# A change to a kernel

A Trainium2 kernel in Tile. Each change is traced through the code before it is run; then its result is given, and at the end why.

## The reference

~~~python
import numpy as np
import jax
import jax.numpy as jnp
def _softmax(x, axis=-1):
    return jax.nn.softmax(x, axis=axis)
def _gelu(x):
    return jax.nn.gelu(x, approximate=True)
def _silu(x):
    return jax.nn.silu(x)
def _sigmoid(x):
    return jax.nn.sigmoid(x)
def _layernorm(x, axis=-1, eps=1e-5):
    m = jnp.mean(x, axis=axis, keepdims=True)
    v = jnp.var(x, axis=axis, keepdims=True)
    return (x - m) / jnp.sqrt(v + eps)
def _scatter_add(tgt, idx, src, axis=0):
    return tgt.at[idx].add(src)
def _segment_sum(src, seg, n):
    return jax.ops.segment_sum(src, seg, n)
kernel_name = 'mk_conv_preact_d1_conv_nchw512_2eafdf'
def setup_inputs(seed: int = 0):
    np.random.seed(seed)
    _w = jnp.asarray
    def _rec_inputs():
        import jax
        import jax.numpy as jnp
        _gk = jax.random.key(seed)
        x = -0.0002928 + 1 * jax.random.normal(jax.random.fold_in(_gk, 1), (8, 512, 32, 32), jnp.float32)
        return x
    x = _rec_inputs()
    def _L0_conv_setup():
        import jax, jax.numpy as jnp
        import numpy as np
        B, C1, C2, N, F, HEADS, E = (8, 512, 512, 2, 32, 4, 0.5)
        C = int(C2 * E)
        HD = C // HEADS
        BN_EPS = 0.001
        def conv2d(x, w, pad):
            return jax.lax.conv_general_dilated(x, w, (1, 1), [(pad, pad), (pad, pad)], dimension_numbers=('NCHW', 'OIHW', 'NCHW'))
        def bn_eval(x, p):
            g, b, m, v = p
            s = (g / jnp.sqrt(v + BN_EPS))[:, None, None]
            return (x - m[:, None, None]) * s + b[:, None, None]
        def cbs(x, w, p, pad):
            return jax.nn.silu(bn_eval(conv2d(x, w, pad), p))
        def bot_attention(x, qkv_w, rw, rh):
            b, c, h, w = x.shape
            hw = h * w
            qkv = conv2d(x, qkv_w, 0).reshape(b, 3, HEADS, HD, hw)
            q, k, v = (qkv[:, 0], qkv[:, 1], qkv[:, 2])
            r = (rw + rh).reshape(1, HEADS, HD, hw)
            logits = jnp.einsum('bhdi,bhdj->bhij', q, k + r) * HD ** (-0.5)
            a = jax.nn.softmax(logits, axis=-1)
            out = jnp.einsum('bhij,bhdj->bhdi', a, v)
            return out.reshape(b, c, h, w)
        key = jax.random.key(seed)
        ks = iter(jax.random.split(key, 32))
        def nrm(shape, s=0.05):
            return jax.random.normal(next(ks), shape, jnp.float32) * s
        def bnp(cc):
            return jnp.stack([1.0 + 0.1 * jax.random.normal(next(ks), (cc,), jnp.float32), 0.1 * jax.random.normal(next(ks), (cc,), jnp.float32), 0.1 * jax.random.normal(next(ks), (cc,), jnp.float32), 0.5 + jax.random.uniform(next(ks), (cc,), jnp.float32)])
        return {'x': jax.random.normal(next(ks), (B, C1, F, F), jnp.float32), 'cv1_w': nrm((2 * C, C1, 1, 1)), 'cv1_bn': bnp(2 * C), 'cv2_w': nrm((C2, (2 + N) * C, 1, 1)), 'cv2_bn': bnp(C2), 'm_cv1_w': nrm((N, C, C, 3, 3)), 'm_cv1_bn': jnp.stack([bnp(C) for _ in range(N)]), 'm_qkv_w': nrm((N, 3 * C, C, 1, 1)), 'm_rw': jax.random.normal(next(ks), (N, 1, HEADS, HD, 1, F), jnp.float32), 'm_rh': jax.random.normal(next(ks), (N, 1, HEADS, HD, F, 1), jnp.float32), 'm_cv2_w': nrm((N, C, C, 1, 1)), 'm_cv2_bn': jnp.stack([bnp(C) for _ in range(N)])}
    _L0_conv_all = _L0_conv_setup()
    _L0_conv_in = {k: v for k, v in _L0_conv_all.items() if k in ('cv1_w', 'cv1_bn', 'cv2_w', 'cv2_bn', 'm_cv1_w', 'm_cv1_bn', 'm_qkv_w', 'm_rw', 'm_rh', 'm_cv2_w', 'm_cv2_bn', )}
    del _L0_conv_all
    return {
        "x": x,
        "L0_conv_cv1_w": _L0_conv_in["cv1_w"],
        "L0_conv_cv1_bn": _L0_conv_in["cv1_bn"],
        "L0_conv_cv2_w": _L0_conv_in["cv2_w"],
        "L0_conv_cv2_bn": _L0_conv_in["cv2_bn"],
        "L0_conv_m_cv1_w": _L0_conv_in["m_cv1_w"],
        "L0_conv_m_cv1_bn": _L0_conv_in["m_cv1_bn"],
        "L0_conv_m_qkv_w": _L0_conv_in["m_qkv_w"],
        "L0_conv_m_rw": _L0_conv_in["m_rw"],
        "L0_conv_m_rh": _L0_conv_in["m_rh"],
        "L0_conv_m_cv2_w": _L0_conv_in["m_cv2_w"],
        "L0_conv_m_cv2_bn": _L0_conv_in["m_cv2_bn"],
    }
def reference(x, L0_conv_cv1_w, L0_conv_cv1_bn, L0_conv_cv2_w, L0_conv_cv2_bn, L0_conv_m_cv1_w, L0_conv_m_cv1_bn, L0_conv_m_qkv_w, L0_conv_m_rw, L0_conv_m_rh, L0_conv_m_cv2_w, L0_conv_m_cv2_bn):
    import jax
    import jax.numpy as jnp
    def _L0_conv_ref(x, cv1_w, cv1_bn, cv2_w, cv2_bn, m_cv1_w, m_cv1_bn, m_qkv_w, m_rw, m_rh, m_cv2_w, m_cv2_bn):
        import jax, jax.numpy as jnp
        import numpy as np
        B, C1, C2, N, F, HEADS, E = (8, 512, 512, 2, 32, 4, 0.5)
        C = int(C2 * E)
        HD = C // HEADS
        BN_EPS = 0.001
        def conv2d(x, w, pad):
            return jax.lax.conv_general_dilated(x, w, (1, 1), [(pad, pad), (pad, pad)], dimension_numbers=('NCHW', 'OIHW', 'NCHW'))
        def bn_eval(x, p):
            g, b, m, v = p
            s = (g / jnp.sqrt(v + BN_EPS))[:, None, None]
            return (x - m[:, None, None]) * s + b[:, None, None]
        def cbs(x, w, p, pad):
            return jax.nn.silu(bn_eval(conv2d(x, w, pad), p))
        def bot_attention(x, qkv_w, rw, rh):
            b, c, h, w = x.shape
            hw = h * w
            qkv = conv2d(x, qkv_w, 0).reshape(b, 3, HEADS, HD, hw)
            q, k, v = (qkv[:, 0], qkv[:, 1], qkv[:, 2])
            r = (rw + rh).reshape(1, HEADS, HD, hw)
            logits = jnp.einsum('bhdi,bhdj->bhij', q, k + r) * HD ** (-0.5)
            a = jax.nn.softmax(logits, axis=-1)
            out = jnp.einsum('bhij,bhdj->bhdi', a, v)
            return out.reshape(b, c, h, w)
        t = cbs(x, cv1_w, cv1_bn, 0)
        ys = [t[:, :C], t[:, C:]]
        for i in range(N):
            yi = ys[-1]
            z = cbs(yi, m_cv1_w[i], m_cv1_bn[i], 1)
            z = bot_attention(z, m_qkv_w[i], m_rw[i], m_rh[i])
            z = jax.nn.silu(bn_eval(conv2d(z, m_cv2_w[i], 0), m_cv2_bn[i]))
            ys.append(yi + z)
        return cbs(jnp.concatenate(ys, axis=1), cv2_w, cv2_bn, 0)
    def _gn(v, G=32, eps=1e-5):
        B_, C_, H_, W_ = v.shape
        g = v.reshape(B_, G, C_ // G, H_, W_)
        m = jnp.mean(g, axis=(2, 3, 4), keepdims=True)
        s = jnp.var(g, axis=(2, 3, 4), keepdims=True)
        return ((g - m) / jnp.sqrt(s + eps)).reshape(v.shape)
    def _ln_c(v, eps=1e-6):
        m = jnp.mean(v, axis=1, keepdims=True)
        s = jnp.var(v, axis=1, keepdims=True)
        return (v - m) / jnp.sqrt(s + eps)
    def _ln_t(v, eps=1e-5):
        m = jnp.mean(v, axis=-1, keepdims=True)
        s = jnp.var(v, axis=-1, keepdims=True)
        return (v - m) / jnp.sqrt(s + eps)
    def _to_tokens(v):
        B_, C_, H_, W_ = v.shape
        return v.reshape(B_, C_, H_ * W_).transpose(0, 2, 1)
    def _from_tokens(t, like):
        B_, C_, H_, W_ = like.shape
        return t.transpose(0, 2, 1).reshape(B_, C_, H_, W_)
    x = x + _L0_conv_ref(_gn(x), L0_conv_cv1_w, L0_conv_cv1_bn, L0_conv_cv2_w, L0_conv_cv2_bn, L0_conv_m_cv1_w, L0_conv_m_cv1_bn, L0_conv_m_qkv_w, L0_conv_m_rw, L0_conv_m_rh, L0_conv_m_cv2_w, L0_conv_m_cv2_bn)
    return x
~~~

## The kernel

This version passes the check below.

~~~python
from contextlib import ExitStack
from types import SimpleNamespace
import concourse.bass as bass
import concourse.tile as tile
from concourse import mybir
from concourse._compat import with_exitstack
from concourse.bass import ts
from concourse.masks import make_identity
F32 = mybir.dt.float32
I32 = mybir.dt.int32
AF = mybir.ActivationFunctionType
ALU = mybir.AluOpType
AX = mybir.AxisListType
PSUM = bass.MemoryType.PSUM
PE = mybir.EngineType.PE
P = 128
BN_EPS = 1e-3
GN_EPS = 1e-5
GROUP = 16
HD = 64
SUM_MAX, SUM_MIN = 1e18, 1e-18
@with_exitstack
def kernel_body(
    ctx: ExitStack,
    tc: tile.TileContext,
    x: bass.AP,
    cv1_w: bass.AP,
    cv1_bn: bass.AP,
    cv2_w: bass.AP,
    cv2_bn: bass.AP,
    m_cv1_w: bass.AP,
    m_cv1_bn: bass.AP,
    m_qkv_w: bass.AP,
    m_rw: bass.AP,
    m_rh: bass.AP,
    m_cv2_w: bass.AP,
    m_cv2_bn: bass.AP,
    out: bass.AP,
):
    nc = tc.nc
    B, C1, HW = x.shape
    C2 = out.shape[1]
    N, C = m_cv1_w.shape[:2]
    F = m_rw.shape[2]
    NX = C1 // P
    NM = C // P
    NO = C2 // P
    NJ = HW // P
    HALF = 512
    NH = HW // HALF
    ROWS = HALF // F
    SCALE = HD**-0.5
    NT, NW = F // 4, F // 2
    PAIRS = 3
    NC = 4
    const = ctx.enter_context(tc.tile_pool(name="const", bufs=1))
    fast = ctx.enter_context(ExitStack())
    act = fast.enter_context(tc.tile_pool(name="act", bufs=1))
    def load_x(pool, b, c, bufs):
        xt = pool.tile([P, HW], F32, tag="x", name="x", bufs=bufs)
        src = x[b, ts(c, P), :] if isinstance(b, int) else x[bass.ds(b, 1), ts(c, P), :][0]
        nc.sync.dma_start(xt, src)
        return xt
    xs = [load_x(act, 0, c, NX) for c in range(NX)]
    def ring(shape, name):
        return const.tile(shape, F32, tag="u", name=name, bufs=5)
    def load_w1():
        w = ring([P, NX, 2 * C], "w1")
        nc.sync.dma_start(w, cv1_w.rearrange("(k p) o -> p k o", p=P))
        return w
    def load_w2():
        nk = (2 + N) * NM // 2
        ws = [ring([P, nk, C2], f"w2_{i}") for i in range(2)]
        for i, w in enumerate(ws):
            nc.sync.dma_start(w, cv2_w[ts(i, nk * P), :].rearrange("(k p) o -> p k o", p=P))
        return ws
    w1 = load_w1()
    bn_chunks = []
    def bn_slot(src, n):
        at = len(bn_chunks)
        for c in range(n):
            bn_chunks.append(src[ts(c, P), :])
        return at
    bn_cv1 = bn_slot(cv1_bn, NX)
    bn_m1 = [bn_slot(m_cv1_bn[n], NM) for n in range(N)]
    bn_m2 = [bn_slot(m_cv2_bn[n], NM) for n in range(N)]
    bn_cv2 = bn_slot(cv2_bn, NO)
    NBN = len(bn_chunks)
    bnp = const.tile([P, NBN, 4], F32, name="bnp")
    for i, src in enumerate(bn_chunks):
        nc.gpsimd.dma_start(bnp[:, i, :], src)
    qkv_sb = const.tile([P, N, NM, 3 * C], F32, name="qkv_sb")
    m2_sb = const.tile([P, N, NM, C], F32, name="m2_sb")
    rw_sb = const.tile([P, N, NM, F], F32, name="rw_sb")
    rh_sb = const.tile([P, N, NM, F], F32, name="rh_sb")
    def load_bottleneck(n):
        nc.sync.dma_start(qkv_sb[:, n], m_qkv_w[n].rearrange("(k p) o -> p k o", p=P))
        nc.sync.dma_start(rw_sb[:, n], m_rw[n].rearrange("(k p) f -> p k f", p=P))
        nc.sync.dma_start(rh_sb[:, n], m_rh[n].rearrange("(k p) f -> p k f", p=P))
        nc.sync.dma_start(m2_sb[:, n], m_cv2_w[n].rearrange("(k p) o -> p k o", p=P))
    ident = const.tile([P, P], F32, name="ident")
    make_identity(nc, ident)
    ones = const.tile([P, HD], F32, name="ones")
    nc.gpsimd.memset(ones, 1.0)
    gmat = const.tile([P, P // GROUP, GROUP], F32, name="gmat")
    nc.gpsimd.memset(gmat, 1.0 / GROUP)
    nc.gpsimd.affine_select(
        out=gmat, in_=gmat, compare_op=ALU.is_ge, fill=0.0, base=0,
        pattern=[[-GROUP, P // GROUP], [0, GROUP]], channel_multiplier=1,
    )
    nc.gpsimd.affine_select(
        out=gmat, in_=gmat, compare_op=ALU.is_ge, fill=0.0, base=GROUP - 1,
        pattern=[[GROUP, P // GROUP], [0, GROUP]], channel_multiplier=-1,
    )
    gmat = gmat.rearrange("p g c -> p (g c)")
    mhalf = const.tile([P, max(NBN, NX)], F32, name="mhalf")
    nc.gpsimd.memset(mhalf, -0.5)
    ypad = []
    for n in range(N + 1):
        yp = const.tile([P, NM, F + 2, F], F32, name=f"ypad{n}")
        for c in range(NM):
            nc.gpsimd.memset(yp[:, c, 0, :], 0.0)
            nc.gpsimd.memset(yp[:, c, F + 1, :], 0.0)
        ypad.append(yp)
    spare = const.tile([P, 1], F32, name="spare")
    nc.gpsimd.memset(spare, 0.0)
    sh = const.tile([P, NBN], F32, name="sh")
    bh = const.tile([P, NBN], F32, name="bh")
    rstd = const.tile([P, NBN], F32, name="rstd")
    nc.vector.tensor_scalar(rstd, bnp[:, :, 3], BN_EPS, None, ALU.add)
    nc.gpsimd.tensor_tensor(rstd, rstd, mhalf[:, :NBN], ALU.pow)
    nc.vector.tensor_tensor(sh, bnp[:, :, 0], rstd, ALU.mult)
    nc.vector.tensor_tensor(bh, bnp[:, :, 2], sh, ALU.mult)
    nc.vector.tensor_tensor(bh, bnp[:, :, 1], bh, ALU.subtract)
    for at in bn_m1:
        nc.vector.tensor_scalar(sh[:, at : at + NM], sh[:, at : at + NM], 1 / 48, None, ALU.mult)
    u_dram = [
        [[tc.dram_tile([P, NM, 2, NC, P], F32, name=f"u{n}{oc}{i}") for i in range(PAIRS)] for oc in range(NM)]
        for n in range(N)
    ]
    def new_u(name):
        return ring([P, NM, 2, NC, P], name)
    def make_u(n, oc, k, us, tag, raw_tag, bufs=(1, 1)):
        raw = act.tile([P, 9, P], F32, tag=raw_tag, name="raw", bufs=bufs[1])
        nc.sync.dma_start(raw, m_cv1_w[n, ts(k, P), :, ts(oc, P)])
        g0, g1, g2 = (raw[:, 3 * r : 3 * r + 3, :] for r in range(3))
        tmp = act.tile([P, 5, 3, P], F32, tag=tag, name="u_tmp", bufs=bufs[0])
        both, other, rows = tmp[:, 0], tmp[:, 1], tmp[:, 2:4]
        stt, tt = nc.vector.scalar_tensor_tensor, nc.vector.tensor_tensor
        for i in range(PAIRS):
            if i == 0:
                nc.scalar.mul(other, g1, -4.0)
                tt(both, g0, g2, ALU.add)
                stt(rows[:, 0], both, -4.0, other, ALU.mult, ALU.add)
                stt(rows[:, 1], both, -4.0, other, ALU.mult, ALU.subtract)
            elif i == 1:
                stt(both, g2, 4.0, g0, ALU.mult, ALU.add)
                stt(rows[:, 0], g1, 2.0, both, ALU.mult, ALU.add)
                stt(rows[:, 1], g1, -2.0, both, ALU.mult, ALU.add)
            else:
                nc.scalar.mul(rows[:, 0], g0, 6.0)
                nc.scalar.mul(rows[:, 1], g2, 24.0)
            u = us[i][:, k]
            c0, c1, c2 = (rows[:, :, c, :] for c in range(3))
            ends = tmp[:, 4, 0:2, :]
            tt(ends, c0, c2, ALU.add)
            tt(u[:, :, 1, :], ends, c1, ALU.add)
            tt(u[:, :, 2, :], ends, c1, ALU.subtract)
            nc.scalar.mul(u[:, :, 0, :], c0, 2.0)
            nc.scalar.mul(u[:, :, 3, :], c2, 2.0)
            if k == NM - 1:
                nc.gpsimd.dma_start(u_dram[n][oc][i], us[i])
    def load_u(n, oc, i):
        u = new_u("u")
        nc.sync.dma_start(u, u_dram[n][oc][i])
        return u
    NSUM = B * N * NM * NH
    QP = 2 * HALF // P
    sums_all = const.tile([P, NSUM, QP], F32, name="sums_all")
    def img(ap):
        return ap.rearrange("p (h w) -> p h w", w=F)
    def inner(yp, c, half):
        return yp[:, c, 1 + half * ROWS : 1 + (half + 1) * ROWS, :].rearrange("p h w -> p (h w)")
    def stages(act, small, ps_big, ps_av, n_pt):
        def silu(dst, src, k):
            return nc.scalar.activation(dst, src, AF.Silu, scale=sh[:, k : k + 1], bias=bh[:, k : k + 1])
        def table_of(func):
            nc.scalar.activation(spare, spare, func)
        def conv1x1(w_of, rhs_of, nk, ks=None, ps=None):
            if ps is None:
                ps = ps_big.tile([P, NH, HALF], F32, tag="big", name="ps")
            for k in range(nk) if ks is None else ks:
                for half in range(NH):
                    nc.tensor.matmul(
                        ps[:, half, :], w_of(k), rhs_of(k, half), start=(k == 0), stop=(k == nk - 1)
                    )
            return ps
        def tiles_in(yp):
            stt, tt = nc.vector.scalar_tensor_tensor, nc.vector.tensor_tensor
            vs, ecs = [], []
            for i in range(PAIRS):
                v_all = act.tile([P, NM, 2, NC, NT * NW], F32, tag="pt", name="v_in", bufs=n_pt)
                for k in range(NM):
                    y = yp[:, k]
                    def rows(a, n=1, step=1):
                        return bass.AP(
                            tensor=y.tensor, offset=y[:, a : a + 1, :].offset,
                            ap=[y.ap[0], [4 * F, NT], [step * F, n], [1, F]],
                        )
                    def flat(ap):
                        return ap.rearrange("p t a w -> p t (a w)")
                    def tmp(tag):
                        return act.tile([P, NT, 2, F], F32, tag=tag, name="w_tmp", bufs=2)
                    e = act.tile([P, 2, NT, F + 2], F32, tag="acc", name="w_rows", bufs=2)
                    nc.gpsimd.memset(e[:, :, :, 0:1], 0.0)
                    nc.gpsimd.memset(e[:, :, :, F + 1 : F + 2], 0.0)
                    to = [e[:, r, :, 1 : F + 1] for r in range(2)]
                    if i == 0:
                        ba = tmp("rs")
                        stt(flat(ba), flat(rows(1, 2)), -4.0, flat(rows(3, 2)), ALU.mult, ALU.add)
                        tt(to[0], ba[:, :, 1], ba[:, :, 0], ALU.add)
                        tt(to[1], ba[:, :, 1], ba[:, :, 0], ALU.subtract)
                    elif i == 1:
                        ec = tmp("wt")
                        ecs.append(ec)
                        tt(flat(ec), flat(rows(3, 2)), flat(rows(1, 2)), ALU.subtract)
                        stt(to[0], ec[:, :, 0], 2.0, ec[:, :, 1], ALU.mult, ALU.add)
                        stt(to[1], ec[:, :, 0], -2.0, ec[:, :, 1], ALU.mult, ALU.add)
                    else:
                        ec, g = ecs[k], tmp("rs")
                        tt(g, rows(0, 2, 5), rows(2, 2), ALU.subtract)
                        stt(to[0], g[:, :, 0], 4.0, ec[:, :, 1], ALU.mult, ALU.add)
                        stt(to[1], ec[:, :, 0], -4.0, g[:, :, 1], ALU.mult, ALU.add)
                    v = v_all[:, k].rearrange("p r c (t j) -> p r t j c", j=NW)
                    def pairs_of(a):
                        return e[:, :, :, a : a + F].rearrange("p r t (j b) -> p r t j b", b=2)
                    mid = pairs_of(1)
                    tt(v[..., 1], mid[..., 0], mid[..., 1], ALU.add)
                    tt(v[..., 2], mid[..., 1], mid[..., 0], ALU.subtract)
                    tt(v[..., 0::3], pairs_of(0), pairs_of(2), ALU.subtract)
                vs.append(v_all)
            return vs
        def columns_out(r, ps):
            m2 = act.tile([P, 2, NT * NW], F32, tag="h", name="m2", bufs=2)
            nc.scalar.copy(m2, ps[:, :, 2, :])
            nc.vector.tensor_tensor(r[..., 0], ps[:, :, 1, :], m2, ALU.add)
            nc.vector.tensor_tensor(r[..., 1], ps[:, :, 1, :], m2, ALU.subtract)
            nc.vector.tensor_tensor(r[..., 0], ps[:, :, 0, :], r[..., 0], ALU.add)
            nc.vector.scalar_tensor_tensor(r[..., 1], ps[:, :, 3, :], -1.0, r[..., 1], ALU.mult, ALU.add)
        def rows_out(dst, r12, r34, ends):
            sd = act.tile([P, 2, 2, NT * F], F32, tag="acc", name="sd", bufs=2)
            s_, d_, big_s, big_d = sd[:, 0, 0], sd[:, 0, 1], sd[:, 1, 0], sd[:, 1, 1]
            stt, tt = nc.vector.scalar_tensor_tensor, nc.vector.tensor_tensor
            def tiles(ap):
                return ap.rearrange("p (t w) -> p t w", w=F)
            def to(r):
                return dst.rearrange("p (t r w) -> p r t w", r=4, w=F)[:, r]
            def first():
                for i, rr in enumerate((r12, r34)):
                    tt(sd[:, i, 0], rr[:, 0], rr[:, 1], ALU.add)
                    tt(sd[:, i, 1], rr[:, 0], rr[:, 1], ALU.subtract)
                stt(to(1), tiles(big_d), 2.0, tiles(d_), ALU.mult, ALU.add)
                stt(to(2), tiles(big_s), 4.0, tiles(s_), ALU.mult, ALU.add)
            def last():
                tt(ends, ends, sd[:, 0], ALU.add)
                tt(to(0), tiles(ends[:, 0]), tiles(big_s), ALU.add)
                stt(to(3), tiles(big_d), 8.0, tiles(ends[:, 1]), ALU.mult, ALU.add)
            return first, last
        def gn_stats(mv, c, xt):
            st = small.tile([P, NH, 6], F32, tag="st", name="st")
            for half in range(NH):
                nc.vector.bn_stats(st[:, half, :], xt[:, ts(half, HALF)])
            nc.vector.bn_aggr(mv[:, c, :], st.rearrange("p a b -> p (a b)"))
        def gn_mean(mv):
            ps = ps_big.tile([P, NX], F32, tag="big", name="gm_ps")
            nc.tensor.matmul(ps, gmat, mv[:, :, 0], start=True, stop=True)
            gm = small.tile([P, NX], F32, tag="gm", name="gm")
            dev = small.tile([P, NX], F32, tag="dev", name="dev")
            nc.vector.tensor_copy(gm, ps)
            nc.vector.tensor_tensor(dev, mv[:, :, 0], gm, ALU.subtract)
            nc.vector.tensor_tensor(dev, dev, dev, ALU.mult)
            nc.vector.tensor_tensor(dev, dev, mv[:, :, 1], ALU.add)
            return gm, dev
        def gn_rstd(dev):
            ps = ps_big.tile([P, NX], F32, tag="big", name="gv_ps")
            nc.tensor.matmul(ps, gmat, dev, start=True, stop=True)
            gr = small.tile([P, NX], F32, tag="gr", name="gr")
            nc.vector.tensor_scalar(gr, ps, GN_EPS, None, ALU.add)
            nc.gpsimd.tensor_tensor(gr, gr, mhalf[:, :NX], ALU.pow)
            return gr
        def group_norm(xts):
            mv = small.tile([P, NX, 2], F32, tag="mv", name="mv", bufs=2)
            def stats(cs):
                for c in cs:
                    gn_stats(mv, c, xts[c])
            def apply(cs, gm, gr):
                for c in cs:
                    last = nc.vector.tensor_scalar(
                        xts[c], xts[c], gm[:, c : c + 1], gr[:, c : c + 1], ALU.subtract, ALU.mult
                    )
                return last
            stats(range(NX // 2))
            yield
            stats(range(NX // 2, NX))
            gm, dev = gn_mean(mv)
            yield
            gr = gn_rstd(dev)
            apply(range(NX // 2), gm, gr)
            yield
            yield apply(range(NX // 2, NX), gm, gr)
        def project(n, z):
            q = act.tile([P, NM, HW], F32, tag="q", name="q")
            kr = act.tile([P, NM, HW], F32, tag="k", name="kr")
            vT = act.tile([P, NJ, C], F32, tag="v", name="vT")
            def qk(c):
                for which in (1, 0):
                    o = which * C + c * P
                    ps = conv1x1(
                        lambda k: qkv_sb[:, n, k, o : o + P], lambda k, half: z[:, k, ts(half, HALF)], NM
                    )
                    for half in range(NH):
                        if which == 0:
                            nc.scalar.copy(q[:, c, ts(half, HALF)], ps[:, half, :])
                            continue
                        dst = img(kr[:, c, ts(half, HALF)])
                        rw = rw_sb[:, n, c, :].unsqueeze(1).to_broadcast([P, ROWS, F])
                        rh = rh_sb[:, n, c, ts(half, ROWS)].unsqueeze(2).to_broadcast([P, ROWS, F])
                        nc.vector.tensor_tensor(dst, img(ps[:, half, :]), rw, ALU.add)
                        nc.vector.tensor_tensor(dst, dst, rh, ALU.add)
            qk(0)
            per = NH * HALF // C
            for j0 in range(0, NJ, per):
                ps = ps_big.tile([P, per, C], F32, tag="big", name="v_ps")
                for j in range(per):
                    for k in range(NM):
                        nc.tensor.matmul(
                            ps[:, j, :], z[:, k, ts(j0 + j, P)], qkv_sb[:, n, k, 2 * C : 3 * C],
                            start=(k == 0), stop=(k == NM - 1),
                        )
                for g in range(0, per, per // NH):
                    nc.scalar.copy(vT[:, j0 + g : j0 + g + per // NH, :], ps[:, g : g + per // NH, :])
            for c in range(1, NM):
                qk(c)
            return q, kr, vT
        def attention_fast(n, z, at, behind):
            q, kr, vT = project(n, z)
            ao = act.tile([P, NM, HW], F32, tag="z", name="ao")
            groups = [(c, half) for c in range(NM) for half in range(NH)]
            steps = [(g, j) for g in range(len(groups)) for j in range(NJ)]
            PAIR = 2
            pairs = [steps[i : i + PAIR] for i in range(0, len(steps), PAIR)]
            pts, accs, avs = {}, {}, {}
            def logits(pair):
                g, j0 = pair[0]
                c, half = groups[g]
                pt = act.tile([P, PAIR, 2, HALF], F32, tag="pt", name="pt", bufs=n_pt)
                pts[pair[0]] = pt
                for i, (_, j) in enumerate(pair):
                    ps = ps_big.tile([P, 2, HALF], F32, tag="big", name="l_ps")
                    for hd in range(2):
                        r = slice(hd * HD, (hd + 1) * HD)
                        for kh in range(2):
                            o = j * P + kh * HD
                            nc.tensor.matmul(
                                ps[kh * HD : (kh + 1) * HD, hd, :], kr[r, c, o : o + HD],
                                q[r, c, ts(half, HALF)], start=True, stop=True,
                            )
                    nc.scalar.activation(pt[:, i], ps, AF.Exp, scale=SCALE)
                if j0 == 0:
                    accs[g] = act.tile([P, 2, HALF], F32, tag="acc", name="acc", bufs=2)
                    return nc.vector.tensor_tensor(accs[g], pt[:, 0], pt[:, 1], ALU.add)
                for i in range(PAIR):
                    ins = nc.vector.tensor_tensor(accs[g], accs[g], pt[:, i], ALU.add)
                return ins
            def times_v(pair):
                g, j0 = pair[0]
                c, half = groups[g]
                pt = pts.pop(pair[0])
                if j0 == 0:
                    avs[g] = ps_av.tile([P, 2, HALF], F32, tag="av", name="av_ps")
                for i, (_, j) in enumerate(pair):
                    for kh in range(2):
                        r = slice(kh * HD, (kh + 1) * HD)
                        for hd in range(2):
                            o = c * P + hd * HD
                            nc.tensor.matmul(
                                avs[g][hd * HD : (hd + 1) * HD, kh, :], vT[r, j, o : o + HD],
                                pt[r, i, hd, :], start=(j == 0), stop=(j == NJ - 1),
                            )
                if j0 + PAIR == NJ:
                    av = avs.pop(g)
                    dst = ao[:, c, ts(half, HALF)]
                    nc.scalar.copy(dst, av[:, 0])
                    nc.vector.tensor_tensor(dst, av[:, 1], dst, ALU.add)
            def sums(g):
                ps = ps_big.tile([P, 2, HALF], F32, tag="big", name="s_ps")
                acc = accs.pop(g)
                for kh in range(2):
                    r = slice(kh * HD, (kh + 1) * HD)
                    for hd in range(2):
                        nc.tensor.matmul(
                            ps[hd * HD : (hd + 1) * HD, kh, :], ones[r], acc[r, hd, :],
                            start=True, stop=True,
                        )
                s_dram = tc.dram_tile([2, 2, HALF], F32, name=f"s_dram{at + g}")
                rows = [act.tile([P, HALF], F32, tag=t, name="s_row", bufs=2) for t in ("h", "t")]
                for kh, row in enumerate(rows):
                    nc.scalar.copy(row, ps[:, kh, :])
                    for hd in range(2):
                        nc.sync.dma_start(s_dram[kh, hd : hd + 1, :], row[hd * HD : hd * HD + 1, :])
                return ps, rows, s_dram
            def total(g, s_dram):
                cs = small.tile([P, 2, QP], F32, tag="cs", name="cs", bufs=2)
                nc.sync.dma_start(cs, s_dram.rearrange("k h (i r) -> (h i) k r", r=QP))
                nc.vector.tensor_tensor(sums_all[:, at + g, :], cs[:, 0], cs[:, 1], ALU.add)
                return sums_all[:, at + g, :]
            def spread(g, s_dram):
                rs = act.tile([P, HALF], F32, tag="rs", name="rs", bufs=2)
                rc = small.tile([P, QP], F32, tag="rc", name="rc", bufs=2)
                nc.vector.reciprocal(rc, total(g, s_dram))
                r_dram = tc.dram_tile([2, HALF], F32, name=f"r_dram{at + g}")
                nc.sync.dma_start(r_dram.rearrange("h (i r) -> (h i) r", r=QP), rc)
                for hd in range(2):
                    nc.sync.dma_start(
                        rs[hd * HD : (hd + 1) * HD, :], r_dram[hd : hd + 1, :].to_broadcast([HD, HALF])
                    )
                return rs
            def scale(g, rs):
                c, half = groups[g]
                dst = ao[:, c, ts(half, HALF)]
                nc.vector.tensor_tensor(dst, dst, rs, ALU.mult)
            NQ = NJ // PAIR
            s_drams, rss = {}, {}
            for i in range(len(pairs) + 1):
                if i < len(pairs):
                    added = logits(pairs[i])
                    g, at_q = divmod(i, NQ)
                    with tc.issue_after(added.ins):
                        if at_q == NQ - 2 and g > 0:
                            rss[g - 1] = spread(g - 1, s_drams[g - 1])
                        if at_q == 0 and g > 1:
                            scale(g - 2, rss.pop(g - 2))
                if i > 0:
                    times_v(pairs[i - 1])
                    g, j0 = pairs[i - 1][0]
                    if j0 == 0:
                        if g > 0:
                            s_drams[g - 1] = sums(g - 1)[2]
                        with tc.issue_after(added.ins):
                            behind.get(g, lambda: None)()
            with tc.issue_after(added.ins):
                behind.get(len(groups), lambda: None)()
            g = len(groups) - 1
            ps, rows, s_dram = sums(g)
            with tc.issue_after(added.ins):
                behind.get(len(groups) + 1, lambda: None)()
            scale(g - 1, rss.pop(g - 1))
            rs = act.tile([P, HALF], F32, tag="rs", name="rs", bufs=2)
            nc.vector.tensor_tensor(rs, ps[:, 1, :], rows[0], ALU.add)
            nc.vector.reciprocal(rs, rs)
            scale(g, rs)
            return ao, lambda: total(g, s_dram)
        def attention_general(n, z):
            IB = 256
            NIB = HW // IB
            NIC = IB // P
            q, kr, vT = project(n, z)
            ao = act.tile([P, NM, HW], F32, tag="z", name="ao")
            for c in range(NM):
                for ib in range(NIB):
                    sums = small.tile([P, NIC, 2], F32, tag="sums", name="sums")
                    pts = [act.tile([P, NJ, IB], F32, tag="pt", name="gpt", bufs=n_pt) for _ in range(2)]
                    for ic in range(NIC):
                        i0 = ib * IB + ic * P
                        for hd in range(2):
                            r = slice(hd * HD, (hd + 1) * HD)
                            ps = ps_big.tile([P, NH, HALF], F32, tag="big", name="l_ps")
                            for half in range(NH):
                                nc.tensor.matmul(
                                    ps[:, half, :], q[r, c, i0 : i0 + P], kr[r, c, ts(half, HALF)],
                                    start=True, stop=True,
                                )
                            nm = small.tile([P, 1], F32, tag="nm", name="nm")
                            flat = ps.rearrange("p a b -> p (a b)")
                            nc.vector.tensor_reduce(nm, flat, AX.X, ALU.max, negate=True)
                            nc.vector.tensor_scalar(nm, nm, SCALE, None, ALU.mult)
                            e = act.tile([P, HW], F32, tag="e", name="e", bufs=1)
                            nc.scalar.activation(
                                e, flat, AF.Exp, bias=nm, scale=SCALE, accum_out=sums[:, ic, hd : hd + 1]
                            )
                            for g in range(0, NJ, 4):
                                tp = ps_av.tile([P, 4, P], F32, tag="av", name="tp")
                                for j in range(4):
                                    nc.tensor.transpose(tp[:, j, :], e[:, ts(g + j, P)], ident)
                                nc.vector.tensor_copy(pts[hd][:, g : g + 4, ts(ic, P)], tp)
                    ri = small.tile([P, NIC, 2], F32, tag="ri", name="ri")
                    nc.vector.reciprocal(ri, sums)
                    rb = small.tile([P, NIC, 2, HD], F32, tag="rb", name="rb", bufs=2)
                    nc.gpsimd.tensor_copy(rb, ri.unsqueeze(3).to_broadcast([P, NIC, 2, HD]))
                    ps = ps_av.tile([P, 2, IB], F32, tag="av", name="av_ps")
                    for ic in range(NIC):
                        nc.tensor.matmul(
                            ps[:, 1, ts(ic, P)], rb[:, ic].rearrange("p a b -> p (a b)"), ident,
                            start=True, stop=True,
                        )
                    for hd in range(2):
                        for j in range(NJ):
                            o = c * P + hd * HD
                            nc.tensor.matmul(
                                ps[hd * HD : (hd + 1) * HD, 0, :], vT[:, j, o : o + HD], pts[hd][:, j, :],
                                start=(j == 0), stop=(j == NJ - 1),
                            )
                    rs = small.tile([P, IB], F32, tag="rs", name="rs", bufs=2)
                    nc.scalar.copy(rs, ps[:, 1, :])
                    nc.vector.tensor_tensor(ao[:, c, ts(ib, IB)], ps[:, 0, :], rs, ALU.mult)
            return ao
        def cv1(w, xts, y0, y1, ocs):
            for oc in ocs:
                ps = conv1x1(lambda k: w[:, k, ts(oc, P)], lambda k, half: xts[k][:, ts(half, HALF)], NX)
                for half in range(NH):
                    dst = y0[:, oc, ts(half, HALF)] if oc < NM else inner(y1, oc - NM, half)
                    silu(dst, ps[:, half, :], bn_cv1 + oc)
        def conv3x3(n, vs, u_of):
            z = act.tile([P, NM, HW], F32, tag="z", name="z")
            for oc in range(NM):
                us = u_of(oc)
                r = act.tile([P, 2, 2, NT * NW, 2], F32, tag="acc", name="r_mid", bufs=2)
                ends = act.tile([P, 2, NT * NW, 2], F32, tag="rs", name="r_ends", bufs=2)
                rs = (r[:, 0], r[:, 1], ends)
                flat = [a.rearrange("p r q o -> p r (q o)") for a in rs]
                first, last = rows_out(z[:, oc, :], *flat)
                for i in range(PAIRS):
                    ps = ps_big.tile([P, 2, NC, NT * NW], F32, tag="big", name="c3_ps")
                    for row in range(2):
                        for col in range(NC):
                            for k in range(NM):
                                nc.tensor.matmul(
                                    ps[:, row, col, :], us[i][:, k, row, col, :], vs[i][:, k, row, col, :],
                                    start=(k == 0), stop=(k == NM - 1),
                                )
                    columns_out(rs[i], ps)
                    if i == 1:
                        first()
                last()
                for half in range(NH):
                    part = z[:, oc, ts(half, HALF)]
                    silu(part, part, bn_m1[n] + oc)
            return z
        def m2(n, ao, yi, dst_of):
            pss = [ps_big.tile([P, NH, HALF], F32, tag="big", name="m2_ps") for _ in range(NM)]
            for half in range(NH):
                for oc in range(NM):
                    for k in range(NM):
                        nc.tensor.matmul(
                            pss[oc][:, half, :], m2_sb[:, n, k, ts(oc, P)], ao[:, k, ts(half, HALF)],
                            start=(k == 0), stop=(k == NM - 1),
                        )
            for half in range(NH):
                for oc in range(NM):
                    t = act.tile([P, HALF], F32, tag="t", name="t", bufs=2)
                    silu(t, pss[oc][:, half, :], bn_m2[n] + oc)
                    last = nc.vector.tensor_tensor(dst_of(oc, half), t, inner(yi, oc, half), ALU.add)
            return last
        def cv2_products(w2, ys, oc, ks, ps=None):
            def cat(k, half):
                part, c = divmod(k, NM)
                if part in (1, 2):
                    return inner(ys[part], c, half)
                return ys[part][:, c, ts(half, HALF)]
            nk = (2 + N) * NM
            return conv1x1(lambda k: w2[2 * k // nk][:, k % (nk // 2), ts(oc, P)], cat, nk, ks, ps)
        def cv2(b, w2, ys, begun=None):
            def rows_of(dram, oc, half):
                if isinstance(b, int):
                    return dram[b, ts(oc, P), ts(half, HALF)]
                return dram[bass.ds(b, 1), ts(oc, P), ts(half, HALF)][0]
            def residual(oc, half):
                t = act.tile([P, HALF], F32, tag="xr", name="x_res", bufs=2)
                nc.gpsimd.dma_start(t, rows_of(x, oc, half))
                return t
            pieces = [(oc, half) for oc in range(NO) for half in range(NH)]
            res = [residual(*pieces[0]), residual(*pieces[1])]
            for i, (oc, half) in enumerate(pieces):
                if half == 0:
                    ks = range((2 + N) * NM)
                    if i == 0 and begun is not None:
                        ps = cv2_products(w2, ys, oc, ks[-NM:], begun)
                    else:
                        ps = cv2_products(w2, ys, oc, ks)
                t = act.tile([P, HALF], F32, tag="t", name="t", bufs=2)
                silu(t, ps[:, half, :], bn_cv2 + oc)
                nc.vector.tensor_tensor(t, t, res.pop(0), ALU.add)
                q = nc.sync if isinstance(b, int) and i + 2 >= len(pieces) and b == B - 1 else nc.gpsimd
                q.dma_start(rows_of(out, oc, half), t)
                if i + 2 < len(pieces):
                    res.append(residual(*pieces[i + 2]))
        return SimpleNamespace(**locals())
    small = fast.enter_context(tc.tile_pool(name="small", bufs=4))
    ps_big = fast.enter_context(tc.tile_pool(name="ps_big", bufs=3, space=PSUM))
    ps_av = fast.enter_context(tc.tile_pool(name="ps_av", bufs=1, space=PSUM))
    s = stages(act, small, ps_big, ps_av, 3)
    def new_y0():
        return act.tile([P, NM, HW], F32, tag="y0", name="y0", bufs=2)
    Y0S, Y1S = range(NM), range(NM, 2 * NM)
    us = {}
    def make_all(n, oc):
        for i in range(PAIRS):
            us[oc, i] = new_u("u_new")
        for k in range(NM):
            make_u(n, oc, k, [us[oc, i] for i in range(PAIRS)], "q", "kv"[k])
    with tc.issue_after([*s.group_norm(xs)][-1].ins):
        make_all(0, 0)
    y0 = new_y0()
    s.cv1(w1, xs, y0, ypad[0], [*Y1S, *Y0S])
    vs = s.tiles_in(ypad[0])
    load_bottleneck(0)
    nxt = None
    for b in range(B):
        more = b + 1 < B
        y1, y1n, y2 = ypad[b % 2], ypad[(b + 1) % 2], ypad[N]
        def u_of(n):
            def of(oc):
                if b == 0 and (oc, 0) not in us:
                    make_all(n, oc)
                return [us.pop((oc, i)) if (oc, i) in us else load_u(n, oc, i) for i in range(PAIRS)]
            return of
        z = s.conv3x3(0, vs, u_of(0))
        if b == 0:
            load_bottleneck(1)
        if more:
            xs = [load_x(act, b + 1, c, NX) for c in range(NX)]
        norm = s.group_norm(xs) if more else iter(())
        groups = iter(range(NM * NH))
        def ahead():
            nonlocal w1
            g = next(groups)
            next(norm, None)
            if g == 0:
                if more:
                    w1 = load_w1()
                for at in ((0, 0), (0, 1), (0, 2), (1, 0)):
                    if b > 0:
                        us[at] = load_u(1, *at)
                    elif at[0] == 0:
                        us[at] = new_u("u_new")
            if b == 0 and g < NM:
                make_u(1, 0, g, [us[0, i] for i in range(PAIRS)], "y0", "pt", (2, 3))
        def first():
            nonlocal nxt
            if more:
                nxt = new_y0()
                s.cv1(w1, xs, nxt, y1n, Y1S[: NM // 2])
        def second():
            if more:
                s.cv1(w1, xs, nxt, y1n, Y1S[NM // 2 :])
        NG = NM * NH
        ao, check = s.attention_fast(0, z, b * N * NM * NH, {**{g: ahead for g in range(NG)}, NG: first, NG + 1: second})
        last = s.m2(0, ao, y1, lambda oc, half: inner(y2, oc, half))
        if more:
            s.cv1(w1, xs, nxt, y1n, Y0S)
        vs = s.tiles_in(y2)
        with tc.issue_after(last.ins):
            check()
        z = s.conv3x3(1, vs, u_of(1))
        w2 = begun = None
        def ahead():
            nonlocal w2
            w2 = load_w2()
            if more:
                for i in range(PAIRS):
                    us[0, i] = load_u(0, 0, i)
        def first():
            nonlocal begun
            begun = s.cv2_products(w2, (y0, y1, y2), 0, range(N * NM))
        def second():
            s.cv2_products(w2, (y0, y1, y2), 0, range(N * NM, (1 + N) * NM), begun)
        ao, check = s.attention_fast(1, z, (b * N + 1) * NM * NH, {1: ahead, NG: first, NG + 1: second})
        ylast = act.tile([P, NM, HW], F32, tag="v", name="ylast")
        last = s.m2(1, ao, y2, lambda oc, half: ylast[:, oc, ts(half, HALF)])
        with tc.issue_after(last.ins):
            check()
            if more:
                vs = s.tiles_in(y1n)
        s.cv2(b, w2, (y0, y1, y2, ylast), begun)
        y0 = nxt
    ends = const.tile([P, 2], F32, name="ends")
    flat_sums = sums_all.rearrange("p a b -> p (a b)")
    nc.vector.tensor_reduce(ends[:, 0:1], flat_sums, AX.X, ALU.max)
    nc.vector.tensor_reduce(ends[:, 1:2], flat_sums, AX.X, ALU.min)
    good = const.tile([P, 1], F32, name="good")
    nc.vector.tensor_scalar(ends[:, 0:1], ends[:, 0:1], SUM_MAX, None, ALU.is_lt)
    nc.vector.tensor_scalar(ends[:, 1:2], ends[:, 1:2], SUM_MIN, None, ALU.is_gt)
    nc.vector.tensor_tensor(good, ends[:, 0:1], ends[:, 1:2], ALU.mult)
    g_ps = ps_av.tile([1, 1], F32, tag="av", name="g_ps")
    nc.tensor.matmul(g_ps, good, ones[:, 0:1], start=True, stop=True)
    n_good = const.tile([1, 1], I32, name="n_good")
    nc.vector.tensor_copy(n_good, g_ps)
    fast.close()
    held = nc.values_load(n_good[0:1, 0:1])
    with tc.If(held < P):
        with ExitStack() as gs:
            g_act = gs.enter_context(tc.tile_pool(name="g_act", bufs=1))
            g_small = gs.enter_context(tc.tile_pool(name="g_small", bufs=4))
            g_big = gs.enter_context(tc.tile_pool(name="g_big", bufs=2, space=PSUM))
            g_av = gs.enter_context(tc.tile_pool(name="g_av", bufs=2, space=PSUM))
            g = stages(g_act, g_small, g_big, g_av, 3)
            with tc.For_i(0, B, 1) as b:
                xts = [load_x(g_act, b, c, NX) for c in range(NX)]
                for _ in g.group_norm(xts):
                    pass
                g_y0 = g_act.tile([P, NM, HW], F32, tag="y0", name="y0")
                g.cv1(load_w1(), xts, g_y0, ypad[0], range(2 * NM))
                yi = ypad[0]
                for n in range(N):
                    z = g.conv3x3(n, g.tiles_in(yi), lambda oc: [load_u(n, oc, i) for i in range(PAIRS)])
                    ao = g.attention_general(n, z)
                    if n + 1 < N:
                        g.m2(n, ao, yi, lambda oc, half: inner(ypad[N], oc, half))
                        yi = ypad[N]
                g_last = g_act.tile([P, NM, HW], F32, tag="v", name="ylast")
                g.m2(N - 1, ao, yi, lambda oc, half: g_last[:, oc, ts(half, HALF)])
                g.cv2(b, load_w2(), (g_y0, ypad[0], ypad[N], g_last))
_ORDER = [
    "x", "cv1_w", "cv1_bn", "cv2_w", "cv2_bn", "m_cv1_w", "m_cv1_bn", "m_qkv_w", "m_rw", "m_rh",
    "m_cv2_w", "m_cv2_bn",
]
def _laid_out(inputs):
    import numpy as np
    a = {k.removeprefix("L0_conv_"): np.asarray(v) for k, v in inputs.items()}
    b, c1, f, _ = a["x"].shape
    n, c = a["m_cv1_w"].shape[:2]
    a["x"] = a["x"].reshape(b, c1, f * f)
    for k in ("cv1_w", "cv2_w"):
        a[k] = a[k][:, :, 0, 0].T
    for k in ("m_qkv_w", "m_cv2_w"):
        a[k] = a[k][:, :, :, 0, 0].transpose(0, 2, 1)
    a["m_cv1_w"] = a["m_cv1_w"].transpose(0, 2, 3, 4, 1).reshape(n, c, 9, c)
    for k in ("cv1_bn", "cv2_bn"):
        a[k] = a[k].T
    for k in ("m_cv1_bn", "m_cv2_bn"):
        a[k] = a[k].transpose(0, 2, 1)
    for k in ("m_rw", "m_rh"):
        a[k] = a[k].reshape(n, c, f)
    return {k: np.ascontiguousarray(a[k]) for k in _ORDER}
def kernel(**inputs):
    import concourse.bacc as bacc
    from concourse.bass_utils import run_bass_kernel_spmd
    shape = tuple(inputs["x"].shape)
    laid = _laid_out(inputs)
    nc = bacc.Bacc("TRN2", target_bir_lowering=False, num_devices=1)
    arrays, args = {}, []
    for name in _ORDER:
        a = laid[name]
        arrays[f"in_{name}_dram"] = a
        args.append(
            nc.dram_tensor(f"in_{name}_dram", a.shape, mybir.dt.from_np(a.dtype), kind="ExternalInput").ap()
        )
    flat = (shape[0], shape[1], shape[2] * shape[3])
    args.append(nc.dram_tensor("out_0_dram", flat, F32, kind="ExternalOutput").ap())
    with tile.TileContext(nc) as tc:
        kernel_body(tc, *args)
    r = run_bass_kernel_spmd(nc, [arrays], core_ids=[0])
    return r.results[0]["out_0_dram"].reshape(shape)
~~~

## The check

Each version is built for the chip and then run in the instruction-level simulator with its race detector on. The run must end, and the outputs must be finite and agree with the reference within bounds. A version can fail by a data race, a semaphore race, a deadlock, NaN or inf, wrong values, a read of memory that it has not written, or a refusal by the build. The simulator fills memory that was never written with NaN and refuses most reads of bytes that still belong to an earlier tile. Tile gives a tile its slot at its first write; tiles of one tag take their slots in the order in which the code first writes them, while other ready work may be reordered; a deadlock over slots is found when the kernel is built.

## Change 1, to the kernel above

~~~diff
--- before.py
+++ after.py
@@ -365,7 +365,10 @@
                                 ps[kh * HD : (kh + 1) * HD, hd, :], kr[r, c, o : o + HD],
                                 q[r, c, ts(half, HALF)], start=True, stop=True,
                             )
-                    nc.scalar.activation(pt[:, i], ps, AF.Exp, scale=SCALE)
+                    exp = nc.scalar.activation(pt[:, i], ps, AF.Exp, scale=SCALE)
+                if pair is pairs[-1]:
+                    with tc.issue_after(exp.ins):
+                        table_of(AF.Silu)
                 if j0 == 0:
                     accs[g] = act.tile([P, 2, HALF], F32, tag="acc", name="acc", bufs=2)
                     return nc.vector.tensor_tensor(accs[g], pt[:, 0], pt[:, 1], ALU.add)
@@ -544,7 +547,9 @@
                 last()
                 for half in range(NH):
                     part = z[:, oc, ts(half, HALF)]
-                    silu(part, part, bn_m1[n] + oc)
+                    last_silu = silu(part, part, bn_m1[n] + oc)
+            with tc.issue_after(last_silu.ins):
+                table_of(AF.Exp)
             return z
         def m2(n, ao, yi, dst_of):
             pss = [ps_big.tile([P, NH, HALF], F32, tag="big", name="m2_ps") for _ in range(NM)]
~~~

### Trace

1. The diff, hunk by hunk.
- Hunk 1, `logits` in `attention_fast`: names the Exp result `exp`; on the last pair adds `table_of(AF.Silu)` under `tc.issue_after(exp.ins)`. Touches `spare` in pool `const` and the ScalarE queue.
- Hunk 2, `conv3x3`: names the SiLU result `last_silu`; after the `oc` loop adds `table_of(AF.Exp)` under `tc.issue_after(last_silu.ins)`. Touches `spare` and ScalarE, in the fast path and in the `tc.If` / `tc.For_i` path.
- No pool, tag, PSUM bank, shape or index changes. No block is removed, so no wait is lost.

2. The operand. `table_of` is `nc.scalar.activation(spare, spare, func)`, which had no caller before. `spare = const.tile([P, 1], F32, name="spare")` is SBUF, fp32, 128 partitions by 1 element, legal for ScalarE as input and output. An in-place activation is elementwise: `silu(part, part, ...)` has the same form, and one element per partition leaves no partial overlap. `table_of` is defined at the head of `stages`, so both closures resolve the name.

3. Is `spare` read before it is written? `nc.gpsimd.memset(spare, 0.0)` writes all 128 partitions and is traced before `stages` is first called. The first reader is the Exp at the end of `s.conv3x3(0, vs, u_of(0))` for b = 0. This is a GpSimd write followed by a ScalarE read of one tile, a tracked read-after-write for which Tile generates the semaphore. `const` is entered on `ctx`, not on `fast`, so `fast.close()` leaves the slot live.

4. When does hunk 1 fire? NM = 2 and NH = 2 give 4 groups; NJ = 8 gives 32 steps and 16 pairs. `logits(pairs[i])` passes the list object itself, so `pair is pairs[-1]` holds only at i = 15: pair [(3, 6), (3, 7)], j0 = 6. At i = 0 (j0 = 0) and i = 7 nothing is added. The `if` stands outside the `for i, (_, j)` loop, so `exp` is the Exp for j = 7. The returned `ins` is still the VectorE add, and `added.ins` is unchanged.

5. Do the values in `spare` overflow? Every call reads the previous call's output, so the order per batch is Exp (conv3x3 n = 0), Silu (attention 0), Exp, Silu: 16 Exp/Silu rounds over B = 8. The map is x → silu(exp(x)), with silu(e) = e·sigmoid(e).
- Round 1: exp(0) = 1; silu(1) = 0.731.
- Round 2: exp(0.731) = 2.077; sigmoid 0.889; silu = 1.846. End of b = 0.
- Round 3: exp(1.846) = 6.33; sigmoid 0.998; silu = 6.32.
- Round 4: exp(6.32) ≈ 557; silu ≈ 557. End of b = 1.
- Round 5: exp(557) exceeds the fp32 maximum of about 3.4e38, reached near exp(88.7). The result is +inf.
No line resets `spare` between calls; the memset is its only other writer. So the Exp at the end of `conv3x3(0, ...)` for b = 2 writes inf into all 128 partitions, and the Silu after it reads inf.

6. Could another order avoid it? The read-after-write chain on `spare` fixes the sequence whatever else is reordered. The values do not depend on the inputs. Table error does not rescue it either: the Trainium skill's page "ScalarE: Activation LUTs" gives exp a budget of 400 ULP, a relative error near 5e-5, against an argument of 557 where 88.7 is the limit. The overflow is certain.

7. Does the inf reach the output? `spare` appears only in the memset and in `table_of`; it is no bias, scale or DMA source in the printed code. The outputs therefore keep their values. The inf stands in an intermediate tile, written and then read by a ScalarE instruction. The simulator's test of intermediate values is not printed; the listed failures include NaN or inf on the way.

8. Can the new edges close a cycle? Each `issue_after` edge runs from an earlier ScalarE instruction to a later-traced one on the same engine. The dummy needs no new slot, and only the next dummy waits on it. Neighbours of the hunk 1 call: the Exp into `pt[:, 1]` before it, and the `nc.scalar.copy(dst, av[:, 0])` and cv1 `silu` calls after; none touches `spare`. Neighbours of the hunk 2 call: the SiLU of oc = 1, half = 1, then the copies in `project`. All edges point forward, the dummy needs no new slot and nothing but the next dummy waits on it, so these edges form no deadlock.

9. The fallback path. `g.conv3x3` adds two Exp calls per trip, with edges inside one loop body. It runs only if `held < P`, and `n_good` derives from `sums_all`, which the change leaves alone. If it ran, it would come after the overflow of step 5.

10. Weighing. Steps 2, 3 and 8 find a legal operand, an initialised first read and no cycle; races on `spare` are closed by tracked dependencies. The one fault is the growth 0, 1, 0.73, 2.08, 1.85, 6.33, 6.32, 557, 557, inf, met on every schedule at b = 2. A pass remains possible only if non-finite values in a dead tile go unflagged. The forecast is a failure by inf on the way, at `nc.scalar.activation(spare, spare, func)`.

Verdict before the run: it produces NaN or inf (chance of passing: 27 in 100).

### Result

The version produced NaN or inf.

~~~text
NonfiniteError: dt.float32@spare_120_set:[[1, 128], [1, 1]]_acted has 128 nonfinite elements, 100%
~~~

## Trying a fix

Step 5 already found this fault: `spare_120` is the tile `spare`, `acted` points to `table_of`, and 128 nonfinite elements are its whole [P, 1] column. The repair must stop each call from taking the previous result as input; `mhalf` already holds a constant -0.5 in fp32.

~~~diff
--- before.py
+++ after.py
@@ -186,5 +186,5 @@
             return nc.scalar.activation(dst, src, AF.Silu, scale=sh[:, k : k + 1], bias=bh[:, k : k + 1])
         def table_of(func):
-            nc.scalar.activation(spare, spare, func)
+            nc.scalar.activation(spare, mhalf[:, 0:1], func)
         def conv1x1(w_of, rhs_of, nk, ks=None, ps=None):
             if ps is None:
~~~

Every call now gives about 0.607 for Exp or -0.189 for Silu, whatever came before. `mhalf` is set by one memset over all its columns and only read afterwards, so no new write conflict arises; it lives in `const`, past `fast.close()`. Shapes and space totals stay the same. The remaining risk is that `spare` is now written and never read, or that an `issue_after` edge hides a second fault beyond the third batch. Chance of passing: 90 in 100.

The patched version passed the check.

The run confirms that the whole change builds and passes once `table_of` reads a constant; the patched version was not run on a chip. It cures the fault: no dummy result is an input any more, and both `issue_after` hunks stay. It gives up the read-after-write link between dummy calls. `nc.gpsimd.memset(spare, 0.0)` is now redundant. Neither hunk was tested alone.

## Why change 1 failed

The rule that decides the case comes from the message: a nonfinite activation result is refused even in a tile that feeds no output. Before the change the same in-place line was harmless because `table_of` had no caller. By the code, `spare` was read by nothing but `table_of`, so a chip's outputs would be unaffected and only the checker objects (not run on a chip).

The trace in hindsight. The forecast was right. Step 5 decided it, and its arithmetic recomputes as written, as do the 16 pairs of step 4 and the 5e-5 of step 6. Step 7 rested on an unprinted test and said so; the message settles that doubt, which step 10 repeated: a nonfinite activation result in a tile that feeds no output is flagged. The patched version keeps both `issue_after` edges and builds, which agrees with step 8's finding of no cycle. The trace named no second fault, and the run showed none.

To carry over. When a change starts calling a dummy activation whose input and output are the same tile, iterate the function by hand over all calls in the unrolled loop and see whether the value stays finite. The simulator refuses a nonfinite activation result even where no output depends on it.
